# A change to a kernel

A Trainium2 kernel in raw Bass. Each change is traced through the code before it is run; then its result is given, and at the end why.

## The inputs

From the reference program:

~~~python
kernel_name = 'mk_xattn_seq_d4_seqx_r8_46a64a'
~~~

The reference program's inputs, by name, type and shape:

~~~text
x: float32 [16, 128, 256]
ctx_2048: float32 [16, 128, 256]
mask_BxS2_ik0: int32 [16, 128]
mask_Bx1xSxS2_ff0: float32 [16, 1, 128, 128]
L0_xattn_q_w: float32 [256, 256]
L0_xattn_q_b: float32 [256]
L0_xattn_kv_w: float32 [256, 512]
L0_xattn_kv_b: float32 [512]
L0_xattn_out_w: float32 [256, 256]
L0_xattn_out_b: float32 [256]
L0_xattn_postnorm_w: float32 [256]
L0_xattn_mlp_w1: float32 [256, 1024]
L0_xattn_mlp_b1: float32 [1024]
L0_xattn_mlp_w2: float32 [1024, 256]
L0_xattn_mlp_b2: float32 [256]
L1_xattn_Wq: float32 [256, 256]
L1_xattn_bq: float32 [256]
L1_xattn_Wk: float32 [256, 64]
L1_xattn_bk: float32 [64]
L1_xattn_Wv: float32 [256, 64]
L1_xattn_bv: float32 [64]
L1_xattn_Wo: float32 [256, 256]
L1_xattn_bo: float32 [256]
L1_xattn_gamma: float32 [256]
L1_xattn_beta: float32 [256]
L2_xattn_Wq: float32 [16, 128]
L2_xattn_bq: float32 [16]
L2_xattn_Wk: float32 [16, 128]
L2_xattn_bk: float32 [16]
L2_xattn_Wv: float32 [128, 128]
L2_xattn_bv: float32 [128]
L3_xattn_w_q: float32 [256, 256]
L3_xattn_w_k: float32 [256, 256]
L3_xattn_w_v: float32 [256, 256]
L3_xattn_w_o: float32 [256, 256]
L3_xattn_alpha: float32 []
~~~

## The kernel

This version passes the check below. Parts that the changes do not touch are left out, as marked.

~~~python
from contextlib import ExitStack
import concourse.bass as bass
from concourse import mybir
F32 = mybir.dt.float32
BF16 = mybir.dt.bfloat16
I32 = mybir.dt.int32
ALU = mybir.AluOpType
ACT = mybir.ActivationFunctionType
AX_X = mybir.AxisListType.X
P = 128
B = 16
J = 2
UNITS = B // J
T = J * P
H = 256
KT = H // P
NH0, D0 = 16, 16
NH1, KV1, D1 = 32, 8, 8
G1 = NH1 // KV1
FF = 4 * H
MT = FF // P
D2 = 16
S0, S1 = 96, 72
MASK_ROW = S0
R0 = S0 + 1 + 3
R1 = S1 + 3
OUT_W = 32
MASKED = -1.0e30
LOWEST = -3.4028234e38
# ... lines 30 to 62 stand in the diff
        def sb(name, shape, dt=F32):
            return stack.enter_context(nc.sbuf_tensor(name, shape, dt))
        def signal(name):
            return stack.enter_context(nc.semaphore(name))
        wq0, wk0, wv0, wo0 = (sb(n, [P, KT, H]) for n in ("wq0", "wk0", "wv0", "wo0"))
        w_up, w_down = sb("w_up", [P, KT, FF]), sb("w_down", [P, MT, H])
        wq1, wkv1, wo1 = sb("wq1", [P, KT, H]), sb("wkv1", [P, KT, P]), sb("wo1", [P, KT, H])
        wq2, wk2, wv2 = sb("wq2", [P, D2]), sb("wk2", [P, D2]), sb("wv2", [P, P])
        cols = sb("cols", [P, 20])
        bq0, bk0, norm_w = cols[:, 0:2], cols[:, 2:4], cols[:, 4:6]
        b_up, bq1_raw, bkv1 = cols[:, 6:14], cols[:, 14:16], cols[:, 16:17]
        bq2, bk2, alpha = cols[0:D2, 17:18], cols[0:D2, 18:19], cols[:, 19:20]
        bv0, bo0, b_down, bo1, gamma, beta = (sb(n, [P, H]) for n in ("bv0", "bo0", "b_down", "bo1", "gamma", "beta"))
        bv2 = sb("bv2", [P, P])
        ident, ident_bf = sb("ident", [P, P]), sb("ident_bf", [P, P], BF16)
        bq1 = sb("bq1", [P, KT])
        power = sb("power", [P, J])
        spare = sb("spare", [P, 1 + C_M])
        key3 = sb("key3", [P, KT, H])
        val3 = sb("val3", [P, KT, H])
        h_t = sb("h_t", [P, KT, J, 2, P])
        x_a = sb("x_a", [P, J, H])
        mask_i, mask_b = sb("mask_i", [1, J, P], I32), sb("mask_b", [1, J, 2, P], BF16)
        q0p, k0p = sb("q0p", [P, 3, KT, T], BF16), sb("k0p", [P, 3, KT, 2 * T], BF16)
        q0s, k0s = sb("q0s", [P, NH0, T], BF16), sb("k0s", [P, NH0, 2 * T], BF16)
        v0 = sb("v0", [P, J, 2, NH0, OUT_W])
        m0, m0r, m0p = sb("m0", [P, J, NH0]), sb("m0r", [P, J, NH0]), sb("m0p", [P, J, M0_COLS, NH0], BF16)
        m0t = sb("m0t", [3 * NH0, T], BF16)
        p0 = sb("p0", [P, 2, NH0, P])
        p0_flat = p0[:].rearrange("p s h q -> p (s h q)")
        q0f = p0_flat[:, 0:KT * T].rearrange("p (t q) -> p t q", t=KT)
        k0f = p0_flat[:, KT * T:3 * KT * T].rearrange("p (t q) -> p t q", t=KT)
        up = p0_flat[:, 2048:2048 + MT * T].rearrange("p (m q) -> p m q", m=MT)
        f0t = p0_flat[:, 1536:2048].rearrange("p (t q) -> p t q", t=KT)
        o0t, rc0, o0 = sb("o0t", [P, 512]), sb("rc0", [P, J, NH0]), sb("o0", [P, J, H])
        res0, y0, y0n = sb("res0", [P, J, H]), sb("y0", [P, J, H]), sb("y0n", [P, J, H])
        ss0, ms0, rs0 = sb("ss0", [P, J]), sb("ms0", [P, J]), sb("rs0", [P, J])
        n_t = sb("n_t", [P, KT, T])
        res_b, x1, x1_t = sb("res_b", [P, J, H]), sb("x1", [P, J, H]), sb("x1_t", [P, KT, T])
        kv1f = sb("kv1f", [P, T])
        q1p, k1p = sb("q1p", [P, 3, KT, T], BF16), sb("k1p", [KV1 * D1, 3, T], BF16)
        q1s, k1s = sb("q1s", [R1, NH1, T], BF16), sb("k1s", [P, KV1, T], BF16)
        v1 = sb("v1", [P, J, KV1, OUT_W])
        m_l, m_s = sb("m_l", [P, J, P]), sb("m_s", [P, J, P])
        res1 = sb("res1", [P, J, H])
        masked = sb("masked", [P, 2, G1, P])
        m1, m1r, m1p = sb("m1", [P, J, NH1]), sb("m1r", [P, J, NH1]), sb("m1p", [P, J, 3, NH1], BF16)
        m1t = sb("m1t", [3 * NH1, T], BF16)
        p1 = sb("p1", [P, NH1, P])
        p1_flat = p1[:].rearrange("p h q -> p (h q)")
        p2 = p1_flat[:, 0:1024].rearrange("p (j t m) -> p j t m", j=J, t=KT)
        p2t = p1_flat[:, 1024:2048].rearrange("p (j m n) -> p j m n", j=J, m=KT)
        p3 = p1_flat[:, 2048:2304].rearrange("p (j s) -> p j s", j=J)
        p3t = p1_flat[:, 2304:2560].rearrange("p (j q) -> p j q", j=J)
# ... lines 117 to 130 left out
        tiles_of = {"a": A_TILES, "b": B_TILES, "c": C_TILES, "d": D_TILES}
        bank = {s: [stack.enter_context(nc.psum_tensor(f"bank_{s}{n}", [P, 512], F32)) for n in range(2)] for s in "abcd"}
        made = {s: signal(f"{s}_made") for s in "abcd"}
        read = {s: [signal(f"{s}_read{n}") for n in range(2)] for s in "abcd"}
# ... lines 135 to 156 left out
        def wait_made(eng, s, u, n):
            eng.wait_ge(made[s], u * tiles_of[s] + n + 1)
        def wait_read(eng, s, u, n):
            eng.wait_ge(read[s][n % 2], u * (tiles_of[s] // 2) + n // 2 + 1)
        def wait_bank(pe, s, u, n):
            before(pe, read[s][n % 2], u * (tiles_of[s] // 2) + n // 2)
        def before_made(eng, s, u, n):
            before(eng, made[s], (u - 1) * tiles_of[s] + n + 1)
        def before_read(eng, s, u, n):
            before(eng, read[s][n % 2], (u - 1) * (tiles_of[s] // 2) + n // 2 + 1)
        def tile(s, n):
            return bank[s][n % 2]
        def each_round(eng, steps):
# ... lines 170 to 173 left out
            for i in range(THIRD + 1):
                one(i)
            with eng.Fori(THIRD + 1, UNITS) as i:
                one(i)
            for i in range(UNITS, UNITS + THIRD):
# ... lines 179 to 181 left out
        def _(sp):
# ... lines 183 to 188 left out
            def a_load(u):
                before_made(sp, "b", u, B_KV)
                sp.dma_start(h_t[:, :, :, 0, :], ctx_t[u]).then_inc(s_ha, 16)
                sp.dma_start(h_t[:, :, :, 1, :], x_t[u]).then_inc(s_ha, 16)
# ... lines 193 to 197 left out
            a_load(0)
            load_weights(((wv0, "wv0"), (bv0, "bv0"), (bo0, "bo0"), (ident, "ident")), s_weights0)
            load_weights(((wv3, "wv3"), (wo3, "wo3"), (wq3, "wq3"), (wk3, "wk3"), (wkv1, "wkv1"), (wo0, "wo0"), (w_up, "w_up"),
                          (w_down, "w_down"), (b_down, "b_down"), (wq1, "wq1"), (wo1, "wo1"), (bo1, "bo1"), (gamma, "gamma"),
                          (beta, "beta"), (wq2, "wq2"), (wk2, "wk2"), (wv2, "wv2"), (bv2, "bv2")), s_weights)
            def a_later_load(u):
                if not isinstance(u, int) or u > 0:
                    a_load(u)
# ... lines 206 to 209 left out
            def a_gather(u):
                before_made(sp, "a", u, A_ST + 7 + A_NEXT)
                sp.wait_ge(s_q0, 3 * u + 3)
                for p, block_at in ((0, 0), (1, 3), (2, 5)):
                    for t in range(KT):
                        r = D0 * block_at + 8 * t
                        sp.dma_start(q0s[r:r + 8], q0p[:, p, t, :]).then_inc(s_q0_gather, 16)
                sp.wait_ge(s_k0, 3 * u + 3)
                for p in range(3):
                    for t in range(KT):
                        r = D0 * p + 8 * t
                        sp.dma_start(k0s[r:r + 8], k0p[:, p, t, :]).then_inc(s_k0_gather, 16)
                sp.wait_ge(s_mask_b, u + 1)
                sp.dma_start(k0s[MASK_ROW:MASK_ROW + 1],
                             mask_b[:].rearrange("o j s p -> o (j s p)").unsqueeze(1).broadcast_to([1, NH0, 2 * T])).then_inc(s_k0_stack, 16)
                sp.wait_ge(s_q0_gather, 16 * (6 * u + 6))
                for of, to in ((0, 1), (0, 2), (3, 4)):
                    sp.dma_start(q0s[D0 * to:D0 * to + D0], q0s[D0 * of:D0 * of + D0]).then_inc(s_q0_stack, 16)
                sp.wait_ge(s_k0_gather, 16 * (6 * u + 6))
                sp.dma_start(k0s[3 * D0:5 * D0], k0s[0:2 * D0]).then_inc(s_k0_stack, 16)
                sp.dma_start(k0s[5 * D0:6 * D0], k0s[0:D0]).then_inc(s_k0_stack, 16)
            def a_maxima(u):
                wait_read(sp, "a", u, A_M)
                sp.dma_start(q0s[MASK_ROW + 1:R0], m0t[:]).then_inc(s_m0_stack, 16)
            def b_load(u):
# ... lines 235 to 237 left out
            def b_stack(u):
                before_made(sp, "c", u, C_ST + 7 + C_NEXT)
                sp.wait_ge(s_k1, 4 * u + 4)
                for p in range(3):
                    sp.dma_start(k1s[D1 * p:D1 * p + D1], k1p[:, p, :]).then_inc(s_k1_gather, 16)
                sp.wait_ge(s_q1, 3 * u + 3)
                for p in range(3):
                    for t in range(KT):
                        r = D1 * p + 4 * t
                        sp.dma_start(q1s[r:r + 4], q1p[:, p, t, :]).then_inc(s_q1_gather, 16)
                sp.wait_ge(s_k1_gather, 16 * (3 * u + 3))
                for of, to, n in ((1, 3, 2), (0, 5, 1), (2, 6, 1), (0, 7, 2)):
                    sp.dma_start(k1s[D1 * to:D1 * (to + n)], k1s[D1 * of:D1 * (of + n)]).then_inc(s_k1_stack, 16)
                sp.wait_ge(s_q1_gather, 16 * (6 * u + 6))
                for to in (3, 6):
                    sp.dma_start(q1s[D1 * to:D1 * (to + 3)], q1s[0:3 * D1]).then_inc(s_q1_stack, 16)
            def c_maxima(u):
                wait_read(sp, "c", u, C_M)
                sp.dma_start(q1s[S1:R1], m1t[:]).then_inc(s_m1_stack, 16)
            def d_load(u):
                before_made(sp, "d", u, D_VV)
                sp.dma_start(ctx_d[:], ctx[u]).then_inc(s_ctxd, 16)
                sp.dma_start(ctx_td[:], ctx_t[u]).then_inc(s_ctxd, 16)
            def d_output(u):
                wait_read(sp, "d", u, D_OUT)
                sp.dma_start(out[u], x3[:]).then_inc(s_out, 16)
            each_round(sp, dict(start=start, a_load=a_later_load, a_gather=a_gather, a_maxima=a_maxima, b_load=b_load, b_stack=b_stack,
                                c_maxima=c_maxima, d_load=d_load, d_output=d_output))
            sp.wait_ge(s_out, 16 * UNITS)
        @block.tensor
        def _(pe):
            def dense(dst, lhs, rhs):
                for t in range(KT):
                    mm = pe.matmul(dst, lhs(t), rhs(t), start=(t == 0), stop=(t == KT - 1))
                return mm
            pe.wait_ge(s_weights0, 16 * WEIGHTS0)
            def start(u):
                if isinstance(u, int) and u == 0:
                    pe.wait_ge(s_weights, 16 * WEIGHTS)
                    pe.wait_ge(s_const, CONSTANTS)
                    pe.wait_ge(s_ones, 1)
                    for n, (left, right) in enumerate(((wk3, wq3), (wv3, wo3))):
                        for m in range(KT):
                            mm = dense(bank["d"][n][:, m * H:(m + 1) * H], lambda t: left[:, t, m * P:(m + 1) * P], lambda t: right[:, t, :])
                        mm.then_inc(s_fused, 1)
            def a_project(u, n):
                k = A_Q + n
                if n == 0:
                    pe.wait_ge(s_ha, 16 * (2 * u + 2))
                wait_bank(pe, "a", u, k)
                if n == 0:
                    for m in range(KT):
                        mm = dense(tile("a", k)[:, m * T:(m + 1) * T].rearrange("p (j q) -> p j q", j=J), lambda t: wq0[:, t, m * P:(m + 1) * P],
                                   lambda t: h_t[:, t, :, 1, :])
                else:
                    m = k - A_K
# ... lines 294 to 302 stand in the diff
                dense(tile("b", B_KV)[:, 0:T].rearrange("p (j q) -> p j q", j=J), lambda t: wkv1[:, t, :], lambda t: h_t[:, t, :, 0, :]).then_inc(made["b"], 1)
            def a_scores(u, j, pair):
                if (j, pair) == (0, 0):
                    pe.wait_ge(s_q0_stack, 16 * (3 * u + 3))
                    pe.wait_ge(s_q0_gather, 16 * (6 * u + 6))
# ... lines 308 to 314 stand in the diff
                                       k0s[0:S0 + 1, h, j * 2 * P:(j + 1) * 2 * P], start=True, stop=True)
                    mm.then_inc(made["a"], 1)
            def a_maxima(u):
                pe.wait_ge(s_m0, 4 * u + 4)
                wait_bank(pe, "a", u, A_M)
                for j in range(J):
                    mm = pe.transpose(tile("a", A_M).bitcast(BF16)[0:M0_COLS * NH0, j * P:(j + 1) * P], m0p[:, j].rearrange("p c h -> p (c h)"), ident_bf[:])
                mm.then_inc(made["a"], 1)
            def a_weights(u, j, pair):
                if (j, pair) == (0, 0):
                    pe.wait_ge(s_m0_stack, 16 * (u + 1))
                s = pair // 2
                for g in (pair % 2 * 2, pair % 2 * 2 + 1):
                    k = A_ST + A_NEXT * j + 4 * s + g
                    wait_bank(pe, "a", u, k)
                    for h in range(4 * g, 4 * g + 4):
                        mm = pe.matmul(tile("a", k)[:, (h % 4) * P:(h % 4 + 1) * P], k0s[0:R0, h, (2 * j + s) * P:(2 * j + s + 1) * P],
                                       q0s[0:R0, h, j * P:(j + 1) * P], start=True, stop=True)
                    mm.then_inc(made["a"], 1)
            def a_attend(u, j):
                wait_read(pe, "a", u, A_ST + A_NEXT * j + 7)
                wait_bank(pe, "a", u, A_PV + A_NEXT * j)
                for g in range(4):
                    for s in range(2):
                        for c in range(4):
                            mm = pe.matmul(tile("a", A_PV + A_NEXT * j)[32 * c:32 * c + 32, g * P:(g + 1) * P], v0[:, j, s, 4 * g + c, :],
                                           p0[:, s, 4 * g + c, :], start=(s == 0), stop=(s == 1), tile_position=(0, 32 * c))
                mm.then_inc(made["a"], 1)
            def a_turn(u, j):
                wait_read(pe, "a", u, A_PV + A_NEXT * j)
                wait_bank(pe, "a", u, A_OT + A_NEXT * j)
                for g in range(4):
                    mm = pe.transpose(tile("a", A_OT + A_NEXT * j)[:, g * P:(g + 1) * P], o0t[:, g * P:(g + 1) * P], ident[:])
                mm.then_inc(made["a"], 1)
            def a_join(u):
                wait_bank(pe, "a", u, A_FT)
                wait_read(pe, "a", u, A_OT + A_NEXT)
                for j in range(J):
                    for t in range(KT):
                        mm = pe.transpose(tile("a", A_FT)[:, t * T + j * P:t * T + (j + 1) * P], o0[:, j, t * P:(t + 1) * P], ident[:])
                mm.then_inc(made["a"], 1)
            def a_out(u):
                wait_read(pe, "a", u, A_FT)
                wait_bank(pe, "a", u, A_OUT)
                for j in range(J):
                    mm = dense(tile("a", A_OUT)[:, j * H:(j + 1) * H], lambda t: f0t[:, t, j * P:(j + 1) * P], lambda t: wo0[:, t, :])
                mm.then_inc(made["a"], 1)
            def b_norm(u):
                pe.wait_ge(s_rms, 5 * u + 5)
                wait_bank(pe, "b", u, B_NT)
                for j in range(J):
                    for t in range(KT):
                        mm = pe.transpose(tile("b", B_NT)[:, t * T + j * P:t * T + (j + 1) * P], y0n[:, j, t * P:(t + 1) * P], ident[:])
                mm.then_inc(made["b"], 1)
            def b_up(u, n):
# ... lines 370 to 372 left out
                for m in (2 * n, 2 * n + 1):
                    mm = dense(tile("b", B_UP + n)[:, (m % 2) * T:(m % 2 + 1) * T], lambda t: w_up[:, t, m * P:(m + 1) * P], lambda t: n_t[:, t, :])
# ... lines 375 to 391 left out
            def b_project(u):
                wait_read(pe, "b", u, B_XT)
                wait_bank(pe, "b", u, B_Q)
                for m in range(KT):
                    mm = dense(tile("b", B_Q)[:, m * T:(m + 1) * T], lambda t: wq1[:, t, m * P:(m + 1) * P], lambda t: x1_t[:, t, :])
# ... lines 397 to 403 left out
            def c_scores(u, j, pair):
# ... lines 405 to 416 left out
            def c_maxima(u):
# ... lines 418 to 422 left out
            def c_weights(u, j, pair):
# ... lines 424 to 430 left out
            def c_attend(u, j):
# ... lines 432 to 457 left out
            def c_out(u, j):
# ... lines 459 to 461 left out
                dense(tile("c", C_OUT + j)[:, 0:H], lambda t: f1t[:, t, j * P:(j + 1) * P], lambda t: wo1[:, t, :]).then_inc(made["c"], 1)
            def d_context(u, n):
# ... lines 464 to 475 left out
            def d_context_keys(u):
                wait_bank(pe, "d", u, D_KK)
                for m in range(KT):
                    mm = dense(tile("d", D_KK)[:, m * T:(m + 1) * T], lambda t: key3[:, t, m * P:(m + 1) * P], lambda t: ctx_td[:, t, :])
                mm.then_inc(made["d"], 1)
            def d_context_values(u):
                wait_bank(pe, "d", u, D_VV)
                for j in range(J):
                    mm = dense(tile("d", D_VV)[:, j * H:(j + 1) * H], lambda t: ctx_td[:, t, j * P:(j + 1) * P], lambda t: val3[:, t, :])
                mm.then_inc(made["d"], 1)
            def d_query(u):
# ... lines 487 to 489 left out
            def d_scores(u, j):
# ... lines 491 to 495 left out
            def d_turn(u, j):
# ... lines 497 to 502 left out
            def d_attend(u):
# ... lines 504 to 509 left out
            def d_x(u):
# ... lines 511 to 516 left out
            def d_text_scores(u):
                wait_read(pe, "d", u, D_XT)
                wait_bank(pe, "d", u, D_S3)
                for j in range(J):
                    mm = dense(tile("d", D_S3)[:, j * P:(j + 1) * P], lambda t: x3_t[:, t, j * P:(j + 1) * P], lambda t: kk3[:, t, j * P:(j + 1) * P])
                mm.then_inc(made["d"], 1)
            def d_text(u):
# ... lines 524 to 528 left out
            def d_output(u):
# ... lines 530 to 534 left out
            each_round(pe, dict(start=start, a_project=a_project, a_values=a_values, a_scores=a_scores, a_maxima=a_maxima, a_weights=a_weights,
                                a_attend=a_attend, a_turn=a_turn, a_join=a_join, a_out=a_out, b_keys=b_keys, b_norm=b_norm, b_up=b_up,
                                b_down=b_down_, b_turn=b_turn, b_project=b_project, b_keep=b_keep, c_scores=c_scores, c_maxima=c_maxima,
                                c_weights=c_weights, c_attend=c_attend, c_turn=c_turn, c_join=c_join, c_out=c_out,
                                d_context=d_context, d_context_keys=d_context_keys, d_context_values=d_context_values,
                                d_query=d_query, d_scores=d_scores, d_turn=d_turn, d_attend=d_attend, d_x=d_x,
                                d_text_scores=d_text_scores, d_text=d_text, d_output=d_output))
        @block.scalar
        def _(act):
# ... lines 544 to 553 left out
            def a_project(u, n):
                k = A_Q + n
# ... lines 556 to 561 left out
                else:
                    if n == 1:
                        before(act, s_k0_gather, 16 * 6 * u)
                    m = k - A_K
                    for dst in (k0f, k0p[:, 0]):
                        ins = act.activation(dst[:, m, :], tile("a", k)[:, :], ACT.Identity, bias=bk0[:, m:m + 1])
                ins.then_inc(read["a"][k % 2], 1)
            def b_keys(u):
# ... lines 570 to 572 left out
                act.activation(kv1f[:], tile("b", B_KV)[:, 0:T], ACT.Identity, bias=bkv1).then_inc(read["b"][B_KV % 2], 1)
            def a_weights(u, j, pair):
# ... lines 575 to 577 left out
                for g in (pair % 2 * 2, pair % 2 * 2 + 1):
                    k = A_ST + A_NEXT * j + 4 * s + g
                    wait_made(act, "a", u, k)
                    act.activation(p0[:, s, 4 * g:4 * g + 4, :].rearrange("p h q -> p (h q)"), tile("a", k)[:, :], ACT.Exp,
                                   scale=1.0 / D0).then_inc(read["a"][k % 2], 1)
            def a_attend(u, j):
                wait_made(act, "a", u, A_PV + A_NEXT * j)
                act.activation(o0t[:], tile("a", A_PV + A_NEXT * j)[:, :], ACT.Copy).then_inc(read["a"][(A_PV + A_NEXT * j) % 2], 1)
            def a_join(u):
                wait_made(act, "a", u, A_FT)
                act.activation(f0t.rearrange("p t q -> p (t q)"), tile("a", A_FT)[:, :], ACT.Copy).then_inc(read["a"][A_FT % 2], 1)
            def a_out(u):
                before(act, s_rms, 5 * u)
                before_made(act, "b", u, B_NT)
                wait_read(act, "a", u, A_OUT)
                for j in range(J):
                    act.activation(y0n[:, j, :], y0[:, j, :], ACT.Square, accum_out=ss0[:, j:j + 1]).then_inc(s_rms, 1)
            def b_norm(u):
# ... lines 596 to 599 left out
                ins.then_inc(read["b"][B_NT % 2], 1)
            def b_up_(u, n):
                if n == 0:
                    wait_made(act, "a", u, A_PV + A_NEXT)
                wait_made(act, "b", u, B_UP + n)
                for m in (2 * n, 2 * n + 1):
                    ins = act.activation(up[:, m, :], tile("b", B_UP + n)[:, (m % 2) * T:(m % 2 + 1) * T], ACT.Gelu_apprx_tanh, bias=b_up[:, m:m + 1])
                ins.then_inc(read["b"][(B_UP + n) % 2], 1)
            def b_turn(u):
                wait_made(act, "b", u, B_XT)
                act.activation(x1_t[:].rearrange("p t q -> p (t q)"), tile("b", B_XT)[:, :], ACT.Copy).then_inc(read["b"][B_XT % 2], 1)
            def b_keep(u):
# ... lines 612 to 617 left out
                ins.then_inc(read["b"][B_Q % 2], 1)
            def c_weights(u, j, pair):
# ... lines 620 to 623 left out
            def c_attend(u, j):
                for half in range(2):
                    k = C_PV + C_NEXT * j + half
                    wait_made(act, "c", u, k)
                    act.activation(o1t[:, half, :], tile("c", k)[:, :], ACT.Copy).then_inc(read["c"][k % 2], 1)
            def c_join(u):
                wait_made(act, "c", u, C_FT)
                act.activation(f1t[:].rearrange("p t q -> p (t q)"), tile("c", C_FT)[:, :], ACT.Copy).then_inc(read["c"][C_FT % 2], 1)
            def d_context(u, n):
# ... lines 633 to 635 left out
                act.activation(k2[:].rearrange("p j n -> p (j n)"), tile("d", D_K)[0:D2, :], ACT.Identity, bias=bk2).then_inc(read["d"][D_K % 2], 1)
            def d_context_keys(u):
                wait_made(act, "d", u, D_KK)
                act.activation(kk3[:].rearrange("p t s -> p (t s)"), tile("d", D_KK)[:, :], ACT.Copy).then_inc(read["d"][D_KK % 2], 1)
            def d_context_values(u):
                wait_made(act, "d", u, D_VV)
                act.activation(vv3[:].rearrange("p j o -> p (j o)"), tile("d", D_VV)[:, :], ACT.Copy).then_inc(read["d"][D_VV % 2], 1)
            def d_query(u):
                wait_made(act, "d", u, D_Q)
                act.activation(q2[:].rearrange("p j n -> p (j n)"), tile("d", D_Q)[0:D2, :], ACT.Identity, bias=bq2).then_inc(read["d"][D_Q % 2], 1)
            def d_scores(u, j):
                before(act, s_p2n, 2 * (u - 1) + j + 1)
                act.wait_ge(s_m2, 2 * u + j + 1)
                for t in range(KT):
                    ins = act.activation(p2[:, j, t, :], tile("d", D_S + j)[:, t * H:(t + 1) * H], ACT.Exp, bias=m2[:, j, t:t + 1],
                                         accum_out=sum2[:, j, t:t + 1])
                ins.then_inc(read["d"][(D_S + j) % 2], 1)
            def d_turn(u, j):
                wait_made(act, "d", u, D_PT + j)
                act.activation(p2t[:, j].rearrange("p m n -> p (m n)"), tile("d", D_PT + j)[:, :], ACT.Copy).then_inc(read["d"][(D_PT + j) % 2], 1)
            def d_x(u):
                wait_made(act, "d", u, D_XT)
                act.activation(x3_t.rearrange("p t q -> p (t q)"), tile("d", D_XT)[:, :], ACT.Copy).then_inc(read["d"][D_XT % 2], 1)
            def d_text_scores(u):
                act.wait_ge(s_m3, 2 * u + 2)
                for j in range(J):
                    ins = act.activation(p3[:, j, :], tile("d", D_S3)[:, j * P:(j + 1) * P], ACT.Exp, bias=m3s[:, j:j + 1], scale=1.0 / 16,
                                         accum_out=sum3[:, j:j + 1])
                ins.then_inc(read["d"][D_S3 % 2], 1)
            each_round(act, dict(start=start, a_project=a_project, a_weights=a_weights, a_attend=a_attend, a_join=a_join, a_out=a_out, b_keys=b_keys,
                                 b_norm=b_norm, b_up=b_up_, b_turn=b_turn, b_keep=b_keep, c_weights=c_weights,
                                 c_attend=c_attend, c_join=c_join, d_context=d_context, d_context_keys=d_context_keys,
                                 d_context_values=d_context_values, d_query=d_query, d_scores=d_scores, d_turn=d_turn, d_x=d_x,
                                 d_text_scores=d_text_scores))
        @block.vector
        def _(dve):
            dve.memset(power[:], -0.5).then_inc(s_const, 1)
            dve.memset(mask_b[:, :, 1, :], 0.0).then_inc(s_const, 1)
            dve.memset(m0p[:, :, 3:M0_COLS, :], 0.0).then_inc(s_const, 1)
            dve.memset(v0[:, :, :, :, D0:D0 + 1], 1.0).then_inc(s_const, 1)
            dve.memset(v0[:, :, :, :, D0 + 1:OUT_W], 0.0).then_inc(s_const, 1)
            dve.memset(v1[:, :, :, D1:D1 + 1], 1.0).then_inc(s_const, 1)
            dve.memset(v1[:, :, :, D1 + 1:OUT_W], 0.0).then_inc(s_const, 1)
            dve.memset(k1s[64:P], 1.0).then_inc(s_const, 1)
            dve.memset(q0s[MASK_ROW:P], 1.0).then_inc(s_const, 1)
            dve.wait_ge(s_weights0, 16 * WEIGHTS0)
            def start(u):
                if isinstance(u, int) and u == 0:
                    dve.wait_ge(s_weights, 16 * WEIGHTS)
                    dve.wait_ge(s_const, CONSTANTS)
            def middle(rest, pieces, sem, rested):
                dve.wait_ge(sem, rested)
                dve.tensor_copy(pieces, rest).then_inc(sem, 1)
            def split_maxima(steps, m, rest, pieces, sem):
                dve.tensor_copy(pieces[:, :, 0, :], m).then_inc(sem, 1)
                dve.wait_ge(sem, steps + 1)
                dve.tensor_tensor(rest, m, pieces[:, :, 0, :], ALU.subtract).then_inc(sem, 1)
                dve.wait_ge(sem, steps + 2)
                dve.tensor_copy(pieces[:, :, 1, :], rest).then_inc(sem, 1)
                dve.wait_ge(sem, steps + 3)
                dve.tensor_tensor(pieces[:, :, 2, :], rest, pieces[:, :, 1, :], ALU.subtract).then_inc(sem, 1)
            def a_project(u, n):
                if n == 0:
                    before(dve, s_k0_stack, 16 * 3 * u)
# ... lines 700 to 709 stand in the diff
            def a_scores(u, j, pair):
# ... lines 711 to 723 stand in the diff
                wait_made(dve, "a", u, A_M)
                dve.tensor_copy(m0t[:], tile("a", A_M).bitcast(BF16)[0:3 * NH0, 0:T]).then_inc(read["a"][A_M % 2], 1)
            def a_turn(u, j):
                heads = tile("a", A_OT + A_NEXT * j)[:, :].rearrange("p (h e) -> p h e", h=NH0)
                wait_made(dve, "a", u, A_OT + A_NEXT * j)
                dve.reciprocal(rc0[:, j, :].unsqueeze(2), heads[:, :, D0:D0 + 1]).then_inc(s_rc0, 1)
                dve.wait_ge(s_rc0, 2 * u + j + 1)
                dve.tensor_tensor(o0[:, j, :].rearrange("p (h d) -> p h d", h=NH0), heads[:, :, 0:D0],
                                  rc0[:, j, :].unsqueeze(2).broadcast_to([P, NH0, D0]), ALU.mult).then_inc(read["a"][(A_OT + A_NEXT * j) % 2], 1)
            def a_out(u):
                dve.wait_ge(s_res0, u + 1)
                wait_made(dve, "a", u, A_OUT)
                dve.tensor_tensor(y0[:], tile("a", A_OUT)[:, :].rearrange("p (j h) -> p j h", j=J), res0[:], ALU.add).then_inc(read["a"][A_OUT % 2], 1)
            def a_norm(u):
                dve.wait_ge(s_rms, 5 * u + 2)
                dve.tensor_scalar(ms0[:], ss0[:], 1.0 / H, EPS, ALU.mult, ALU.add).then_inc(s_rms, 1)
                dve.wait_ge(s_rms, 5 * u + 4)
                for j in range(J):
                    ins = dve.tensor_scalar(y0n[:, j, :], y0[:, j, :], rs0[:, j:j + 1], None, ALU.mult)
                ins.then_inc(s_rms, 1)
            def b_add(u):
                dve.wait_ge(s_resb, u + 1)
                before(dve, s_res1, u)
                wait_made(dve, "b", u, B_DOWN)
                dve.tensor_tensor(x1[:], tile("b", B_DOWN)[:, :].rearrange("p (j h) -> p j h", j=J), res_b[:], ALU.add).then_inc(read["b"][B_DOWN % 2], 1)
            def b_keep(u):
                wait_read(dve, "b", u, B_KV)
                before(dve, s_k1_gather, 16 * 3 * u)
                dve.tensor_copy(k1p[:, 0], kv1f[0:KV1 * D1]).then_inc(s_k1, 1)
                before_made(dve, "c", u, C_PV + 1 + C_NEXT)
                wait_made(dve, "b", u, B_V)
                dve.tensor_copy(v1[:, :, :, 0:D1], tile("b", B_V)[:, 0:T].rearrange("p (j c) -> p j c", j=J)[:, :, KV1 * D1:]
                                .rearrange("p j (k d) -> p j k d", d=D1)).then_inc(read["b"][B_V % 2], 1)
            def b_stack(u):
                middle(k1r, k1p[:, 1], s_k1, 4 * u + 2)
                middle(q1f, q1p[:, 1], s_q1, 3 * u + 1)
            def c_scores(u, j, pair):
                if (j, pair) == (0, 0):
                    dve.wait_ge(s_masks1, 16 * (2 * u + 2))
                    before(dve, s_m1, 5 * u)
                for n in (2 * pair, 2 * pair + 1):
                    k = C_S + 8 * j + n
                    wait_made(dve, "c", u, k)
                    dve.memset(spare[:, k + 1:k + 2], 0.0)
                    for g in range(G1):
                        ins = dve.tensor_tensor_reduce(masked[:, k % 2, g, :], tile("c", k)[:, g * P:(g + 1) * P], m_l[:, j, :], 1.0, LOWEST,
                                                       ALU.add, ALU.max, m1[:, j, n * G1 + g:n * G1 + g + 1])
                    ins.then_inc(read["c"][k % 2], 1)
            def c_split(u):
                for n in (14, 15):
                    wait_read(dve, "c", u, C_S + n)
                dve.tensor_scalar(m1[:], m1[:], -1.0, None, ALU.mult).then_inc(s_m1, 1)
                dve.wait_ge(s_m1, 5 * u + 1)
                split_maxima(5 * u + 1, m1[:], m1r[:], m1p, s_m1)
            def c_maxima(u):
                before(dve, s_m1_stack, 16 * u)
                wait_made(dve, "c", u, C_M)
                dve.tensor_copy(m1t[:], tile("c", C_M).bitcast(BF16)[0:3 * NH1, 0:T]).then_inc(read["c"][C_M % 2], 1)
            def c_weights(u, j, pair):
# ... lines 783 to 786 left out
                for kv in (2 * pair, 2 * pair + 1):
                    k = C_ST + C_NEXT * j + kv
                    wait_made(dve, "c", u, k)
                    dve.tensor_tensor(p1[:, kv * G1:(kv + 1) * G1, :], tile("c", k)[:, :].rearrange("p (g s) -> p g s", g=G1),
                                      m_s[:, j:j + 1, :].broadcast_to([P, G1, P]), ALU.add).then_inc(read["c"][k % 2], 1)
            def c_turn(u, j):
                for half in range(2):
# ... lines 794 to 798 left out
                    dve.tensor_tensor(o1[:, j, half * P:(half + 1) * P].rearrange("p (k g d) -> p g k d", k=4, g=G1), heads[:, :, :, 0:D1],
                                      rc1[:, half].unsqueeze(3).broadcast_to([P, G1, 4, D1]), ALU.mult).then_inc(read["c"][k % 2], 1)
            def c_out(u, j):
# ... lines 802 to 805 left out
                dve.tensor_tensor(y1[:, j, :], tile("c", C_OUT + j)[:, 0:H], res1[:, j, :], ALU.add).then_inc(read["c"][(C_OUT + j) % 2], 1)
            def c_norm(u, part):
# ... lines 808 to 811 left out
                elif part == 1:
# ... lines 813 to 817 left out
                    dve.tensor_scalar(ve1[:], mv1[:, :, 1], EPS, None, ALU.add).then_inc(s_ln, 1)
# ... lines 819 to 821 left out
                else:
                    dve.wait_ge(s_ln, 8 * u + 8)
                    before_made(dve, "d", u, D_Q)
                    for j in range(J):
                        ins = dve.scalar_tensor_tensor(out=x2[:, j, :], in0=y1[:, j, :], scalar=rs1[:, j:j + 1], in1=beta[:],
                                                       op0=ALU.mult, op1=ALU.add)
                    ins.then_inc(s_x2, 1)
            def d_context(u, n):
# ... lines 830 to 832 left out
                dve.tensor_tensor(v2[:].rearrange("p j t c -> p (j t) c"), tile("d", D_V)[:, :].rearrange("p (j c) -> p j c", j=J * KT),
                                  bv2[:].unsqueeze(1).broadcast_to([P, J * KT, P]), ALU.add).then_inc(read["d"][D_V % 2], 1)
            def d_scores(u, j):
# ... lines 836 to 838 left out
            def d_scale(u, j):
# ... lines 840 to 845 left out
            def d_attend(u):
                before(dve, s_out, 16 * u)
                wait_made(dve, "d", u, D_PV)
                dve.tensor_tensor(x3[:], tile("d", D_PV)[:, :].rearrange("p (j n) -> p j n", j=J), x2[:], ALU.add).then_inc(read["d"][D_PV % 2], 1)
            def d_text_scores(u):
# ... lines 851 to 854 left out
            def d_text(u):
# ... lines 856 to 860 left out
                dve.tensor_copy(p3t.rearrange("p j q -> p (j q)"), tile("d", D_PT3)[:, 0:T]).then_inc(read["d"][D_PT3 % 2], 1)
            def d_output(u):
                dve.wait_ge(s_r3, 2 * u + 2)
                wait_made(dve, "d", u, D_OUT)
                for j in range(J):
                    ins = dve.scalar_tensor_tensor(out=x3[:, j, :], in0=tile("d", D_OUT)[:, j * H:(j + 1) * H], scalar=ar3[:, j:j + 1],
                                                   in1=x3[:, j, :], op0=ALU.mult, op1=ALU.add)
                ins.then_inc(read["d"][D_OUT % 2], 1)
            each_round(dve, dict(start=start, a_project=a_project, a_values=a_values, a_stack=a_stack, a_scores=a_scores, a_split=a_split,
                                 a_maxima=a_maxima, a_turn=a_turn, a_out=a_out, a_norm=a_norm, b_add=b_add, b_keep=b_keep,
                                 b_stack=b_stack, c_scores=c_scores, c_split=c_split, c_maxima=c_maxima, c_weights=c_weights,
                                 c_turn=c_turn, c_out=c_out, c_norm=c_norm, d_context=d_context, d_scores=d_scores, d_scale=d_scale,
                                 d_attend=d_attend, d_text_scores=d_text_scores, d_text=d_text, d_output=d_output))
        @block.gpsimd
        def _(pool):
# ... lines 876 to 882 left out
            def a_residual(u):
                pool.wait_ge(s_xa, 16 * (u + 1))
                before_read(pool, "a", u, A_OUT)
                pool.tensor_tensor(res0[:], x_a[:], bo0[:].unsqueeze(1).broadcast_to([P, J, H]), ALU.add).then_inc(s_res0, 1)
            def b_residual(u):
                before_read(pool, "b", u, B_DOWN)
                pool.tensor_tensor(res_b[:], x_a[:], b_down[:].unsqueeze(1).broadcast_to([P, J, H]), ALU.add).then_inc(s_resb, 1)
# ... lines 890 to 894 left out
            def a_project(u, n):
                if n == 0:
                    wait_read(pool, "a", u, A_Q)
                    rest(q0f, q0f, q0p[:, 0], s_q0)
                elif n == KT:
                    for m in range(KT):
                        wait_read(pool, "a", u, A_K + m)
                    rest(k0f, k0f, k0p[:, 0], s_k0)
            def a_stack(u):
                low(q0p[:, 2], q0f, q0p[:, 1], s_q0, 3 * u + 2)
                low(k0p[:, 2], k0f, k0p[:, 1], s_k0, 3 * u + 2)
            def a_norm(u):
                pool.wait_ge(s_rms, 5 * u + 3)
                pool.tensor_tensor(rs0[:], ms0[:], power[:], ALU.pow).then_inc(s_rms, 1)
            def b_stack(u):
# ... lines 910 to 916 left out
            def c_residual(u):
# ... lines 918 to 920 left out
                pool.tensor_tensor(res1[:], x1[:], bo1[:].unsqueeze(1).broadcast_to([P, J, H]), ALU.add).then_inc(s_res1, 1)
            def c_norm(u, part):
# ... lines 923 to 926 left out
            each_round(pool, dict(start=start, a_residual=a_residual, b_residual=b_residual, a_project=a_project, a_stack=a_stack, a_norm=a_norm, b_stack=b_stack,
                                  c_residual=c_residual, c_norm=c_norm))
def kernel(**inputs):
# ... lines 930 to 939 left out
    order0, order1, order_k1 = channel_major(NH0, D0), channel_major(NH1, D1), channel_major(KV1, D1)
    kv_w, kv_b = a["L0_xattn_kv_w"].reshape(H, H, 2), a["L0_xattn_kv_b"].reshape(H, 2)
    pad = lambda v: np.concatenate([v, np.zeros(P - v.shape[0], v.dtype)])[:, None]
    w = {
        "wq0": by_partition(a["L0_xattn_q_w"][:, order0]), "wk0": by_partition(kv_w[:, order0, 0]), "wv0": by_partition(kv_w[:, :, 1]),
# ... lines 945 to 955 left out
        "bv0": kv_b[:, 1], "bo0": a["L0_xattn_out_b"], "b_down": a["L0_xattn_mlp_b2"], "bo1": a["L1_xattn_bo"],
# ... lines 957 to 972 left out
~~~

## The check

Each version is built for the chip and then run in the instruction-level simulator with its race detector on. The run must end, and the outputs must be finite and agree with the reference within bounds. A version can fail by a data race, a semaphore race, a deadlock, NaN or inf, wrong values, a read of memory that it has not written, or a refusal by the build. The simulator fills memory that was never written with NaN and refuses most reads of bytes that still belong to an earlier tile.

## Change 1, to the kernel above

~~~diff
--- before.py
+++ after.py
@@ -30,33 +30,32 @@
 M0_COLS = 5
 EPS = 1.0e-6
 WEIGHTS0, WEIGHTS, CONSTANTS = 7, 18, 11
-A_Q, A_K, A_V, A_S, A_M, A_ST, A_PV, A_OT, A_FT, A_OUT, A_TILES, A_VS_NEXT, A_NEXT = 0, 1, 3, 4, 21, 22, 30, 31, 42, 43, 44, 9, 10
+A_Q, A_K, A_V, A_S, A_M, A_ST, A_PV, A_OT, A_FT, A_OUT, A_TILES, A_NEXT = 0, 1, 3, 5, 21, 22, 30, 31, 42, 43, 44, 10
 B_KV, B_NT, B_UP, B_DOWN, B_XT, B_Q, B_V, B_TILES = 0, 1, 2, 6, 7, 8, 9, 10
 C_S, C_M, C_ST, C_PV, C_TR, C_FT, C_OUT, C_TILES, C_NEXT = 0, 16, 17, 25, 27, 41, 42, 44, 12
 D_K, D_V, D_KK, D_VV, D_Q, D_S, D_PT, D_PV, D_XT, D_S3, D_PT3, D_OUT, D_TILES = 0, 1, 2, 3, 4, 5, 7, 9, 10, 11, 12, 13, 14
 LOAD, FIRST, SECOND, THIRD = 0, 1, 2, 3
 ROUND = [
-    (FIRST, "a_residual"), (FIRST, "a_project", 0), (THIRD, "c_scores", 1, 1), (FIRST, "a_project", 1), (THIRD, "c_scores", 1, 2),
-    (SECOND, "b_norm"), (FIRST, "a_project", 2), (THIRD, "c_scores", 1, 3), (SECOND, "b_up", 0), (SECOND, "b_up", 1),
-    (THIRD, "c_split"), (THIRD, "c_maxima"), (FIRST, "a_stack"), (FIRST, "start"), (FIRST, "a_gather"), (SECOND, "b_up", 2),
-    (SECOND, "b_up", 3), (THIRD, "c_weights", 0, 0), (SECOND, "b_down", 0), (THIRD, "c_weights", 0, 1), (SECOND, "b_down", 1),
+    (FIRST, "a_residual"), (FIRST, "a_project", 0), (THIRD, "c_scores", 1, 2), (FIRST, "a_project", 1), (SECOND, "b_norm"),
+    (THIRD, "c_scores", 1, 3), (FIRST, "a_project", 2), (SECOND, "b_up", 0), (THIRD, "c_split"), (SECOND, "b_up", 1),
+    (THIRD, "c_maxima"), (FIRST, "a_stack"), (FIRST, "start"), (FIRST, "a_gather"), (SECOND, "b_up", 2), (SECOND, "b_up", 3),
+    (FIRST, "a_values", 0), (THIRD, "c_weights", 0, 0), (SECOND, "b_down", 0), (THIRD, "c_weights", 0, 1), (SECOND, "b_down", 1),
     (THIRD, "c_weights", 0, 2), (SECOND, "b_down", 2), (THIRD, "c_weights", 0, 3), (SECOND, "b_down", 3), (SECOND, "b_add"),
     (THIRD, "c_attend", 0), (SECOND, "b_turn"), (THIRD, "c_turn", 0), (THIRD, "c_weights", 1, 0), (FIRST, "b_residual"),
-    (SECOND, "b_project"), (THIRD, "c_weights", 1, 1), (FIRST, "a_values", 0), (THIRD, "c_weights", 1, 2),
-    (THIRD, "d_context_values"), (THIRD, "c_weights", 1, 3), (FIRST, "a_scores", 0, 0), (THIRD, "c_attend", 1),
+    (FIRST, "a_values", 1), (THIRD, "c_weights", 1, 1), (SECOND, "b_project"), (THIRD, "c_weights", 1, 2),
+    (THIRD, "c_weights", 1, 3), (FIRST, "a_scores", 0, 0), (THIRD, "d_context_values"), (THIRD, "c_attend", 1),
     (FIRST, "a_scores", 0, 1), (THIRD, "c_turn", 1), (SECOND, "b_keep"), (FIRST, "a_scores", 0, 2), (THIRD, "c_join"),
-    (SECOND, "b_stack"), (FIRST, "a_scores", 0, 3), (THIRD, "c_out", 0), (FIRST, "a_values", 1), (THIRD, "c_out", 1),
-    (SECOND, "c_residual"), (THIRD, "c_norm", 0), (THIRD, "c_norm", 1), (SECOND, "b_load"), (FIRST, "a_scores", 1, 0),
-    (FIRST, "b_keys"), (THIRD, "c_norm", 2), (FIRST, "a_scores", 1, 1), (FIRST, "a_scores", 1, 2), (THIRD, "d_query"),
-    (FIRST, "a_scores", 1, 3), (FIRST, "a_split"), (THIRD, "d_scores", 0), (FIRST, "a_maxima"), (THIRD, "d_scores", 1),
-    (LOAD, "a_load"), (SECOND, "d_load"), (THIRD, "d_scale", 0), (SECOND, "c_scores", 0, 0), (THIRD, "d_turn", 0),
-    (THIRD, "d_scale", 1), (FIRST, "a_weights", 0, 0), (SECOND, "c_scores", 0, 1), (THIRD, "d_turn", 1),
-    (FIRST, "a_weights", 0, 1), (SECOND, "c_scores", 0, 2), (THIRD, "d_attend"), (FIRST, "a_weights", 0, 2),
-    (FIRST, "a_weights", 0, 3), (THIRD, "d_x"), (SECOND, "c_scores", 0, 3), (FIRST, "a_attend", 0), (THIRD, "d_text_scores"),
-    (FIRST, "a_turn", 0), (SECOND, "c_scores", 1, 0), (FIRST, "a_weights", 1, 0), (THIRD, "d_text"), (FIRST, "a_weights", 1, 1),
-    (FIRST, "a_weights", 1, 2), (THIRD, "d_output"), (FIRST, "a_weights", 1, 3), (SECOND, "d_context", 0),
-    (SECOND, "d_context", 1), (FIRST, "a_attend", 1), (FIRST, "a_turn", 1), (SECOND, "d_context_keys"), (FIRST, "a_join"),
-    (FIRST, "a_out"), (FIRST, "a_norm"),
+    (SECOND, "b_stack"), (FIRST, "a_scores", 0, 3), (THIRD, "c_out", 0), (THIRD, "c_out", 1), (SECOND, "c_residual"),
+    (THIRD, "c_norm", 0), (THIRD, "c_norm", 1), (SECOND, "b_load"), (FIRST, "a_scores", 1, 0), (FIRST, "b_keys"),
+    (THIRD, "c_norm", 2), (FIRST, "a_scores", 1, 1), (FIRST, "a_scores", 1, 2), (THIRD, "d_query"), (FIRST, "a_scores", 1, 3),
+    (FIRST, "a_split"), (THIRD, "d_scores", 0), (THIRD, "d_scores", 1), (FIRST, "a_maxima"), (LOAD, "a_load"), (SECOND, "d_load"),
+    (THIRD, "d_scale", 0), (SECOND, "c_scores", 0, 0), (THIRD, "d_turn", 0), (THIRD, "d_scale", 1), (FIRST, "a_weights", 0, 0),
+    (SECOND, "c_scores", 0, 1), (THIRD, "d_turn", 1), (FIRST, "a_weights", 0, 1), (SECOND, "c_scores", 0, 2), (THIRD, "d_attend"),
+    (FIRST, "a_weights", 0, 2), (FIRST, "a_weights", 0, 3), (THIRD, "d_x"), (SECOND, "c_scores", 0, 3), (FIRST, "a_attend", 0),
+    (THIRD, "d_text_scores"), (FIRST, "a_turn", 0), (SECOND, "c_scores", 1, 0), (FIRST, "a_weights", 1, 0), (THIRD, "d_text"),
+    (FIRST, "a_weights", 1, 1), (FIRST, "a_weights", 1, 2), (THIRD, "d_output"), (FIRST, "a_weights", 1, 3),
+    (SECOND, "d_context", 0), (SECOND, "d_context", 1), (FIRST, "a_attend", 1), (SECOND, "c_scores", 1, 1), (FIRST, "a_turn", 1),
+    (SECOND, "d_context_keys"), (FIRST, "a_join"), (FIRST, "a_out"), (FIRST, "a_norm"),
 ]
 def build(nc, x, x_t, ctx, ctx_t, mask0, mask1, mask1_t, w, out):
     with ExitStack() as stack:
@@ -294,9 +293,9 @@
                     mm = dense(tile("a", k)[:, :], lambda t: wk0[:, t, m * P:(m + 1) * P], lambda t: h_t[:, t].rearrange("p j s q -> p (j s q)"))
                 mm.then_inc(made["a"], 1)
             def a_values(u, j):
-                wait_bank(pe, "a", u, A_V + A_VS_NEXT * j)
+                wait_bank(pe, "a", u, A_V + j)
                 for s in range(2):
-                    mm = dense(tile("a", A_V + A_VS_NEXT * j)[:, s * H:(s + 1) * H], lambda t: h_t[:, t, j, s, :], lambda t: wv0[:, t, :])
+                    mm = dense(tile("a", A_V + j)[:, s * H:(s + 1) * H], lambda t: h_t[:, t, j, s, :], lambda t: wv0[:, t, :])
                 mm.then_inc(made["a"], 1)
             def b_keys(u):
                 wait_bank(pe, "b", u, B_KV)
@@ -308,7 +307,7 @@
                     pe.wait_ge(s_k0_stack, 16 * (3 * u + 3))
                     pe.wait_ge(s_k0_gather, 16 * (6 * u + 6))
                 for n in (2 * pair, 2 * pair + 1):
-                    k = A_S + A_VS_NEXT * j + n
+                    k = A_S + 8 * j + n
                     wait_bank(pe, "a", u, k)
                     for h in (2 * n, 2 * n + 1):
                         mm = pe.matmul(tile("a", k)[:, (h % 2) * 2 * P:(h % 2 + 1) * 2 * P], q0s[0:S0 + 1, h, j * P:(j + 1) * P],
@@ -700,10 +699,10 @@
                     dve.wait_ge(s_mask_i, 16 * (u + 1))
                     dve.tensor_scalar(mask_b[:, :, 0, :], mask_i[:], 0.0, MASKED, ALU.is_equal, ALU.mult).then_inc(s_mask_b, 1)
             def a_values(u, j):
-                wait_made(dve, "a", u, A_V + A_VS_NEXT * j)
-                dve.tensor_tensor(v0[:, j, :, :, 0:D0], tile("a", A_V + A_VS_NEXT * j)[:, :].rearrange("p (s h d) -> p s h d", s=2, h=NH0),
+                wait_made(dve, "a", u, A_V + j)
+                dve.tensor_tensor(v0[:, j, :, :, 0:D0], tile("a", A_V + j)[:, :].rearrange("p (s h d) -> p s h d", s=2, h=NH0),
                                   bv0[:].rearrange("p (o h d) -> p o h d", o=1, h=NH0).broadcast_to([P, 2, NH0, D0]),
-                                  ALU.add).then_inc(read["a"][(A_V + A_VS_NEXT * j) % 2], 1)
+                                  ALU.add).then_inc(read["a"][(A_V + j) % 2], 1)
             def a_stack(u):
                 middle(q0f, q0p[:, 1], s_q0, 3 * u + 1)
                 middle(k0f, k0p[:, 1], s_k0, 3 * u + 1)
@@ -711,13 +710,13 @@
                 if (j, pair) == (0, 0):
                     before(dve, s_m0, 4 * u)
                 for n in (2 * pair, 2 * pair + 1):
-                    k = A_S + A_VS_NEXT * j + n
+                    k = A_S + 8 * j + n
                     wait_made(dve, "a", u, k)
                     dve.tensor_reduce(m0[:, j, 2 * n:2 * n + 2], tile("a", k)[:, :].rearrange("p (h n) -> p h n", h=2), AX_X, ALU.max,
                                       negate=True).then_inc(read["a"][k % 2], 1)
             def a_split(u):
-                for n in (6, 7):
-                    wait_read(dve, "a", u, A_S + A_VS_NEXT + n)
+                for n in (14, 15):
+                    wait_read(dve, "a", u, A_S + n)
                 split_maxima(4 * u, m0[:], m0r[:], m0p, s_m0)
             def a_maxima(u):
                 before(dve, s_m0_stack, 16 * u)
~~~

### Trace

1. The diff, hunk by hunk.
- Constants: `A_S` goes from 4 to 5 and `A_VS_NEXT` is removed. Stream "a" tile numbers change; `made["a"]`, `read["a"][0/1]` and `bank_a0/1` are touched.
- ROUND: `a_values 0` moves up behind `b_up 3`; `a_values 1` moves from behind `c_out 0` to behind `b_residual`; `b_project` moves behind `c_weights 1,1`; `d_context_values` moves behind `a_scores 0,0`; `a_maxima` moves behind `d_scores 1`; `c_scores 1,1` moves from THIRD at the round's start to SECOND near its end; `b_norm`, `c_split` and neighbours shift by a place.
- PE `a_values`: tile `A_V + j`.
- PE `a_scores`: `k = A_S + 8 * j + n`.
- DVE `a_values`: tile `A_V + j`, write of `v0[:, j]`.
- DVE `a_scores`: same `k`; `a_split` waits on `A_S + 14` and `A_S + 15`.

2. Do tile numbers match the order in which PE increments `made["a"]`? New PE order: `a_project` 0, 1, 2 (tiles 0, 1, 2), `a_values` 0 (3), `a_values` 1 (4), `a_scores` j=0 (5 to 12), j=1 (13 to 20), `a_maxima` (21), then 22 to 43 unchanged. Both `a_values` stand before `a_scores 0,0` in ROUND. The numbers are contiguous and `A_TILES` = 44 still holds. For u=7, tile 4 gives `wait_made` 7·44+5 = 313.

3. Do the `read` counts match? `wait_bank` for tile n waits `u*22 + n//2` on parity n%2. Tile 3 needs `read[1]` ≥ 22u+1, given by ACT's read of tile 1. Tile 4 needs `read[0]` ≥ 22u+2, given by ACT's read of tile 2. Tile 5 needs `read[1]` ≥ 22u+2 (DVE, tile 3), tile 6 needs `read[0]` ≥ 22u+3 (DVE, tile 4). Each increment on a parity follows the make of its tile, which follows the previous read, so one increment at a time is possible. Tile 21 needs `read[1]` ≥ 22u+10, the read of tile 19.

4. `a_split` reads all of `m0`. `wait_read` of 19 is `read[1]` ≥ 22u+10 and of 20 is `read[0]` ≥ 22u+11, the last two `tensor_reduce` writes. Earlier reduces are counted in those totals. In the passing code 4+9+6 = 19 and 20, the same tiles.

5. Does the earlier DVE write of `v0[:, j]` for unit u overtake PE's read in `a_attend(u-1, j)`? DVE first does `wait_made(dve, "a", u, A_V + j)` = 44u+4+j. `a_attend(u-1, 1)` increments at 44(u-1)+41, lower. The Trainium skill, page "PSUM — Partial Sum Buffer", states that matmuls complete in program order, and the increment rides on the matmul itself. That wait orders the write. The reader `a_attend(u, j)` does `wait_read` of tile 29 or 39: `read[1]` ≥ 22u+15 includes tile 3, and its `wait_bank` of tile 30, `read[0]` ≥ 22u+15, includes tile 4.

6. `h_t` is read by `a_values`. The load is awaited in `a_project` n=0 by `pe.wait_ge(s_ha, 16 * (2 * u + 2))`. The next load waits `before_made(sp, "b", u, B_KV)`, the make of `b_keys(u-1)`, which PE issues after both `a_values` in the new order.

7. Can the moved `a_values` block a queue? PE tile 3 needs only ACT's `a_project 1`, earlier in ROUND. On DVE `a_values 0` follows `a_stack` and precedes `c_weights 0,0`; its one wait is met by the PE step at the same position. In round 0 it follows `start`; `wv0` and `bv0` come under `s_weights0`, awaited at the top of both engines. `a_values 1` needs ACT's `a_project 2`. Every dependency points backwards in ROUND.

8. `c_scores 1,1` as SECOND. Order for one unit: (0,0) to (0,3), (1,0), (1,1) in the SECOND round, then (1,2), (1,3), `c_split` in the THIRD round. Tiles `C_S + 8*j + n`: 8, 9, then 10, 11, then 12 to 15. No other "c" step of PE lies between (1,0) and (1,1), since the THIRD unit's `c_out 1` is earlier. The count of `made["c"]` keeps its sequence. Unit 7 runs SECOND one round before THIRD, and the tail loop `range(UNITS, UNITS + THIRD)` exists for such rounds; the body of `one` is left out.

9. Does DVE's `c_scores 1,1` meet new neighbours? It writes `masked[:, k % 2]`, `spare[:, k+1]` and `m1[:, 1, 8:16]`, and reads `m_l`. `masked[:, 0]` was last written for tile 8; tile 10's make waits for the read of tile 8, so the writes are ordered by semaphore. `m1` is guarded by `before(dve, s_m1, 5 * u)` at (0,0), still earlier. `m_l` is loaded in `b_load`, whose lines are left out; for the next unit it comes a round later, after (1,3). Its DVE neighbours are `d_context` before and `a_turn 1` after, which share no printed buffer with it.

10. `b_project` and stream "b". PE order: `b_turn` (7), `b_project` (8), `b_keep` (9), then `b_keys` of the next unit. `b_project` still lies between `b_turn` and `b_keep`. It waits `wait_read(pe, "b", u, B_XT)`, given by ACT's `b_turn`, earlier.

11. `d_context_values` (tile 3 of "d") still follows `d_context_keys` (2, previous round) and precedes `d_query` (4). `d_load` waits `before_made(sp, "d", u, D_VV)` later in the round. On ACT it now passes nothing of `a_scores`, for which ACT has no step, and `c_weights 1,3` comes before it. `vv3` of the previous unit is read by PE steps with lower `made["d"]` counts, covered by `wait_made(act, "d", u, D_VV)`.

12. The aliases in `p0_flat`: `q0f` is 0:512, `k0f` 512:1536, `f0t` 1536:2048, `up` 2048:4096. ROUND keeps `a_project` before `a_stack`, `b_up` before `b_down`, and `a_weights` after all of them. `b_up_` keeps `wait_made(act, "a", u, A_PV + A_NEXT)` = tile 40, unaffected by the renumbering. `p1` aliases `p2` and `p3`: `c_weights 1,3` and `c_attend 1` still precede `d_scores`.

13. Remaining shifts. `c_split` needs reads of "c" tiles 14 and 15; `c_scores 1,3` precedes it. `a_maxima` on PE waits `s_m0` ≥ 4u+4 from `a_split`, earlier, and now follows `d_scores 1`, which does not depend on it. `b_norm` waits `s_rms` ≥ 5u+5 from the previous round's `a_norm`. `A_ST + 7 + A_NEXT` = 39 in `a_gather` is unchanged. No allocation, operand or instruction type is new.

14. Weighing. The renumbering is contiguous on PE and DVE, streams "b", "c" and "d" keep their own order, and each printed wait points to an earlier step. The riskiest new access is DVE's earlier write of `v0[:, 1]`, closed by `wait_made(dve, "a", u, A_V + j)`. Residual risk lies in left-out lines that could still use the old numbering or order, such as `b_load`. The version should pass.

Verdict before the run: it passes the check (chance of passing: 88 in 100).

### Result

The version passed the check.

## Why change 1 passed

A near version deadlocked:

~~~text
DeadlockException: Deadlock detected!
simulate(): machine quiescent with 65 timeline(s) still parked — deadlock:
  core 0 I-107: parked on SemWait { wait: SyncWait { sync_type: semaphore, id: 105, ant_name: Some("a_read1"), wait_mode: sem_ge_imm, wait_value: Some(11), wait_reg: None }, receive_overhead_ns: 0 }
  core 0 I-3532: parked on SemWait { wait: SyncWait { sync_type: semaphore, id: 101, ant_name: Some("b_made"), wait_mode: sem_ge_imm, wait_value: Some(1), wait_reg: None }, receive_overhead_ns: 8 }
[cut]
~~~

From that version to this one:

~~~diff
--- before.py
+++ after.py
@@ -37,25 +37,24 @@
 LOAD, FIRST, SECOND, THIRD = 0, 1, 2, 3
 ROUND = [
-    (FIRST, "a_residual"), (FIRST, "a_project", 0), (THIRD, "c_scores", 1, 1), (FIRST, "a_project", 1), (THIRD, "c_scores", 1, 2),
-    (SECOND, "b_norm"), (FIRST, "a_project", 2), (THIRD, "c_scores", 1, 3), (SECOND, "b_up", 0), (SECOND, "b_up", 1),
-    (THIRD, "c_split"), (THIRD, "c_maxima"), (FIRST, "a_stack"), (FIRST, "start"), (FIRST, "a_gather"), (SECOND, "b_up", 2),
-    (SECOND, "b_up", 3), (THIRD, "c_weights", 0, 0), (SECOND, "b_down", 0), (THIRD, "c_weights", 0, 1), (SECOND, "b_down", 1),
+    (FIRST, "a_residual"), (FIRST, "a_project", 0), (THIRD, "c_scores", 1, 2), (FIRST, "a_project", 1), (SECOND, "b_norm"),
+    (THIRD, "c_scores", 1, 3), (FIRST, "a_project", 2), (SECOND, "b_up", 0), (THIRD, "c_split"), (SECOND, "b_up", 1),
+    (THIRD, "c_maxima"), (FIRST, "a_stack"), (FIRST, "start"), (FIRST, "a_gather"), (SECOND, "b_up", 2), (SECOND, "b_up", 3),
+    (FIRST, "a_values", 0), (THIRD, "c_weights", 0, 0), (SECOND, "b_down", 0), (THIRD, "c_weights", 0, 1), (SECOND, "b_down", 1),
     (THIRD, "c_weights", 0, 2), (SECOND, "b_down", 2), (THIRD, "c_weights", 0, 3), (SECOND, "b_down", 3), (SECOND, "b_add"),
     (THIRD, "c_attend", 0), (SECOND, "b_turn"), (THIRD, "c_turn", 0), (THIRD, "c_weights", 1, 0), (FIRST, "b_residual"),
-    (SECOND, "b_project"), (THIRD, "c_weights", 1, 1), (FIRST, "a_values", 0), (THIRD, "c_weights", 1, 2),
-    (THIRD, "d_context_values"), (THIRD, "c_weights", 1, 3), (FIRST, "a_scores", 0, 0), (THIRD, "c_attend", 1),
+    (FIRST, "a_values", 1), (THIRD, "c_weights", 1, 1), (SECOND, "b_project"), (THIRD, "c_weights", 1, 2),
+    (THIRD, "c_weights", 1, 3), (FIRST, "a_scores", 0, 0), (THIRD, "d_context_values"), (THIRD, "c_attend", 1),
     (FIRST, "a_scores", 0, 1), (THIRD, "c_turn", 1), (SECOND, "b_keep"), (FIRST, "a_scores", 0, 2), (THIRD, "c_join"),
-    (SECOND, "b_stack"), (FIRST, "a_scores", 0, 3), (THIRD, "c_out", 0), (FIRST, "a_values", 1), (THIRD, "c_out", 1),
-    (SECOND, "c_residual"), (THIRD, "c_norm", 0), (THIRD, "c_norm", 1), (SECOND, "b_load"), (FIRST, "a_scores", 1, 0),
-    (FIRST, "b_keys"), (THIRD, "c_norm", 2), (FIRST, "a_scores", 1, 1), (FIRST, "a_scores", 1, 2), (THIRD, "d_query"),
-    (FIRST, "a_scores", 1, 3), (FIRST, "a_split"), (THIRD, "d_scores", 0), (FIRST, "a_maxima"), (THIRD, "d_scores", 1),
-    (LOAD, "a_load"), (SECOND, "d_load"), (THIRD, "d_scale", 0), (SECOND, "c_scores", 0, 0), (THIRD, "d_turn", 0),
-    (THIRD, "d_scale", 1), (FIRST, "a_weights", 0, 0), (SECOND, "c_scores", 0, 1), (THIRD, "d_turn", 1),
-    (FIRST, "a_weights", 0, 1), (SECOND, "c_scores", 0, 2), (THIRD, "d_attend"), (FIRST, "a_weights", 0, 2),
-    (FIRST, "a_weights", 0, 3), (THIRD, "d_x"), (SECOND, "c_scores", 0, 3), (FIRST, "a_attend", 0), (THIRD, "d_text_scores"),
-    (FIRST, "a_turn", 0), (SECOND, "c_scores", 1, 0), (FIRST, "a_weights", 1, 0), (THIRD, "d_text"), (FIRST, "a_weights", 1, 1),
-    (FIRST, "a_weights", 1, 2), (THIRD, "d_output"), (FIRST, "a_weights", 1, 3), (SECOND, "d_context", 0),
-    (SECOND, "d_context", 1), (FIRST, "a_attend", 1), (FIRST, "a_turn", 1), (SECOND, "d_context_keys"), (FIRST, "a_join"),
-    (FIRST, "a_out"), (FIRST, "a_norm"),
+    (SECOND, "b_stack"), (FIRST, "a_scores", 0, 3), (THIRD, "c_out", 0), (THIRD, "c_out", 1), (SECOND, "c_residual"),
+    (THIRD, "c_norm", 0), (THIRD, "c_norm", 1), (SECOND, "b_load"), (FIRST, "a_scores", 1, 0), (FIRST, "b_keys"),
+    (THIRD, "c_norm", 2), (FIRST, "a_scores", 1, 1), (FIRST, "a_scores", 1, 2), (THIRD, "d_query"), (FIRST, "a_scores", 1, 3),
+    (FIRST, "a_split"), (THIRD, "d_scores", 0), (THIRD, "d_scores", 1), (FIRST, "a_maxima"), (LOAD, "a_load"), (SECOND, "d_load"),
+    (THIRD, "d_scale", 0), (SECOND, "c_scores", 0, 0), (THIRD, "d_turn", 0), (THIRD, "d_scale", 1), (FIRST, "a_weights", 0, 0),
+    (SECOND, "c_scores", 0, 1), (THIRD, "d_turn", 1), (FIRST, "a_weights", 0, 1), (SECOND, "c_scores", 0, 2), (THIRD, "d_attend"),
+    (FIRST, "a_weights", 0, 2), (FIRST, "a_weights", 0, 3), (THIRD, "d_x"), (SECOND, "c_scores", 0, 3), (FIRST, "a_attend", 0),
+    (THIRD, "d_text_scores"), (FIRST, "a_turn", 0), (SECOND, "c_scores", 1, 0), (FIRST, "a_weights", 1, 0), (THIRD, "d_text"),
+    (FIRST, "a_weights", 1, 1), (FIRST, "a_weights", 1, 2), (THIRD, "d_output"), (FIRST, "a_weights", 1, 3),
+    (SECOND, "d_context", 0), (SECOND, "d_context", 1), (FIRST, "a_attend", 1), (SECOND, "c_scores", 1, 1), (FIRST, "a_turn", 1),
+    (SECOND, "d_context_keys"), (FIRST, "a_join"), (FIRST, "a_out"), (FIRST, "a_norm"),
 ]
 def build(nc, x, x_t, ctx, ctx_t, mask0, mask1, mask1_t, w, out):
~~~

The weakest place is the match between tile numbers and issue order. `wait_made` and `wait_bank` only count increments, so tile n of stream "a" must be the (n+1)-th tile that PE makes in a unit. This rule comes from the code. With `A_V + j` and `A_S` = 5, `a_values 1` is tile 4 and must come before the score tiles 5 to 20. The ROUND entry `(FIRST, "a_values", 1)`, now ahead of `(FIRST, "a_scores", 0, 0)`, keeps that order.

The near version had the new numbers, but `a_values 1` still stood behind `c_out 0`. By hand, for unit 0: PE makes tiles 0, 1, 2, 3 and 5, so `made["a"]` is 5. DVE's `wait_made` for tile 5 needs 6. PE's `wait_bank` for tile 6 needs `read["a"][0]` at 3, and it holds 2, from tiles 0 and 2. Neither engine moves.

The printed part of the message names only waits downstream of this pair. `a_read1` at 11 fits `wait_read(sp, "a", u, A_M)`, 21 // 2 + 1, so I-107 is likely SP's `a_maxima`. `b_made` at 1 is tile `B_KV`, which PE issues after the stall, so I-3532 is likely ACT's `b_keys`. The chip was not run.

The trace in hindsight. One slip was found, in step 7: "In round 0 it follows `start`". The tail loop `range(UNITS, UNITS + THIRD)` ends at round 10, which fits unit 7's THIRD steps, so unit 0's FIRST steps fall in round 1; the order behind `start` holds. Steps 2 and 3 decided it: they set the new tile numbers against PE's issue order, and "tile 6 needs `read[0]` ≥ 22u+3 (DVE, tile 4)" is the wait that the near version cannot meet. Step 14 named the `v0[:, 1]` write as riskiest, while the near version broke on the numbering. Some steps rested on left-out lines, among them step 8 on the body of `one`, step 9 on PE's `c_scores` waits and `b_load`, step 11 on the readers of `vv3`. The pass settles those doubts, and step 14's doubt about old numbering in unseen lines, for the simulator only.

To carry over. When waits are computed from tile numbers on counting semaphores and a change renumbers tiles or reorders the schedule, list the tiles in the producer's issue order and check that they run 0, 1, 2 and so on without a gap. Then check that each bank wait is met by a read issued earlier in the schedule.
